# Mamba and FFN block: per-chunk streams for the decay-argument rows, a deeper convolution pipeline with shared buffers, and a second PSUM bank for the early z projection

A Trainium2 kernel in raw Bass, reviewed for correctness before it was run.

## The reference

~~~python
import numpy as np
import jax
import jax.numpy as jnp
def _softmax(x, axis=-1):
    return jax.nn.softmax(x, axis=axis)
def _gelu(x):
    return jax.nn.gelu(x, approximate=True)
def _silu(x):
    return jax.nn.silu(x)
def _sigmoid(x):
    return jax.nn.sigmoid(x)
def _layernorm(x, axis=-1, eps=1e-05):
    m = jnp.mean(x, axis=axis, keepdims=True)
    v = jnp.var(x, axis=axis, keepdims=True)
    return (x - m) / jnp.sqrt(v + eps)
def _scatter_add(tgt, idx, src, axis=0):
    return tgt.at[idx].add(src)
def _segment_sum(src, seg, n):
    return jax.ops.segment_sum(src, seg, n)
kernel_name = 'mk_prb_d1_jaxref_r4_b65854'
def setup_inputs(seed: int=0):
    np.random.seed(seed)
    _w = jnp.asarray
    def _L0_attn_setup():
        import math
        import jax, jax.numpy as jnp
        import numpy as np
        D_MODEL = 512
        EXPAND = 2
        D_INNER = EXPAND * D_MODEL
        HEADDIM = 64
        NHEADS = D_INNER // HEADDIM
        D_STATE = 128
        CHUNK = 64
        D_CONV = 4
        NGROUPS = 1
        X_PROJ_DIM = D_INNER + NHEADS + 2 * NGROUPS * D_STATE
        BATCH, SEQLEN = (2, 1024)
        def segsum(x):
            T = x.shape[-1]
            cs = jnp.cumsum(x, axis=-1)
            ss = cs[..., :, None] - cs[..., None, :]
            mask = jnp.tril(jnp.ones((T, T), dtype=bool))
            return jnp.where(mask, ss, -jnp.inf)
        def ssd(X, A, B, C, block_len):
            b, l = (X.shape[0], X.shape[1])
            g = B.shape[2]
            h = X.shape[2] // g
            c = l // block_len
            X = X.astype(jnp.float32).reshape(b, c, block_len, g, h, HEADDIM)
            B = B.astype(jnp.float32).reshape(b, c, block_len, g, D_STATE)
            C = C.astype(jnp.float32).reshape(b, c, block_len, g, D_STATE)
            A = A.astype(jnp.float32).reshape(b, c, block_len, g, h)
            A = jnp.transpose(A, (0, 3, 4, 1, 2))
            A_cumsum = jnp.cumsum(A, axis=-1)
            L = jnp.exp(segsum(A))
            Y_diag = jnp.einsum('bclgn,bcsgn,bghcls,bcsghp->bclghp', C, B, L, X)
            decay_states = jnp.exp(A_cumsum[..., -1:] - A_cumsum)
            states = jnp.einsum('bclgn,bghcl,bclghp->bcghpn', B, decay_states, X)
            init = jnp.zeros_like(states[:, :1])
            states = jnp.concatenate([init, states], axis=1)
            chunk_A = jnp.pad(A_cumsum[..., -1], ((0, 0), (0, 0), (0, 0), (1, 0)))
            decay_chunk = jnp.exp(segsum(chunk_A))
            new_states = jnp.einsum('bghzc,bcghpn->bzghpn', decay_chunk, states)
            states, final_state = (new_states[:, :-1], new_states[:, -1])
            state_decay_out = jnp.exp(A_cumsum)
            Y_off = jnp.einsum('bclgn,bcghpn,bghcl->bclghp', C, states, state_decay_out)
            Y = (Y_diag + Y_off).reshape(b, l, g * h, HEADDIM)
            final_state = final_state.reshape(b, g * h, HEADDIM, D_STATE)
            return (Y, final_state)
        key = jax.random.key(seed)
        ks = jax.random.split(key, 8)
        s = 0.02
        u = jax.random.uniform(ks[6], (NHEADS,))
        dt0 = jnp.exp(u * (math.log(0.1) - math.log(0.001)) + math.log(0.001))
        inv_dt = dt0 + jnp.log(-jnp.expm1(-dt0))
        dt_std = NHEADS ** (-0.5)
        return {'x': jax.random.normal(ks[0], (BATCH, SEQLEN, D_MODEL), jnp.float32), 'in_proj_w': jax.random.normal(ks[1], (2 * D_INNER, D_MODEL), jnp.float32) * s, 'conv_w': jax.random.normal(ks[2], (D_INNER, D_CONV), jnp.float32) * s, 'conv_b': jnp.zeros((D_INNER,), jnp.float32), 'x_proj_w': jax.random.normal(ks[3], (X_PROJ_DIM, D_INNER), jnp.float32) * s, 'dt_proj_w': jax.random.uniform(ks[4], (NHEADS, NHEADS), jnp.float32, -dt_std, dt_std), 'dt_proj_b': inv_dt, 'A_log': jnp.log(jnp.arange(1, NHEADS + 1, dtype=jnp.float32)), 'D': jnp.ones((NHEADS,), jnp.float32), 'out_proj_w': jax.random.normal(ks[5], (D_MODEL, D_INNER), jnp.float32) * s}
    _L0_attn_in = _L0_attn_setup()
    def _L0_ffn_setup():
        import jax, jax.numpy as jnp
        import numpy as np
        EPS = 1e-08
        def _quantize(w):
            gamma = jnp.mean(jnp.abs(w))
            return jnp.clip(jnp.round(w / (gamma + EPS)), -1.0, 1.0)
        def _bitlinear(x, w):
            return jnp.matmul(x, _quantize(w).T)
        key = jax.random.key(seed)
        k1, k2, k3, k4 = jax.random.split(key, 4)
        d, h = (512, 1408)
        x = jax.random.normal(k1, (4, 512, d), dtype=jnp.float32)
        w1 = jax.random.normal(k2, (h, d), dtype=jnp.float32)
        w2 = jax.random.normal(k3, (h, d), dtype=jnp.float32)
        w3 = jax.random.normal(k4, (d, h), dtype=jnp.float32)
        return {'x': x, 'w1': w1, 'w2': w2, 'w3': w3}
    _L0_ffn_in = _L0_ffn_setup()
    _d = {'L0_attn_x': _L0_attn_in['x'], 'L0_attn_in_proj_w': _L0_attn_in['in_proj_w'], 'L0_attn_conv_w': _L0_attn_in['conv_w'], 'L0_attn_conv_b': _L0_attn_in['conv_b'], 'L0_attn_x_proj_w': _L0_attn_in['x_proj_w'], 'L0_attn_dt_proj_w': _L0_attn_in['dt_proj_w'], 'L0_attn_dt_proj_b': _L0_attn_in['dt_proj_b'], 'L0_attn_A_log': _L0_attn_in['A_log'], 'L0_attn_D': _L0_attn_in['D'], 'L0_attn_out_proj_w': _L0_attn_in['out_proj_w'], 'L0_ffn_w1': _L0_ffn_in['w1'], 'L0_ffn_w2': _L0_ffn_in['w2'], 'L0_ffn_w3': _L0_ffn_in['w3']}
    _x0 = _d['L0_attn_x']
    _d['L0_attn_x'] = jax.random.normal(jax.random.fold_in(jax.random.key(seed), 1), (2, 2048, 512), dtype=_x0.dtype)
    del _x0
    return _d
def reference(L0_attn_x, L0_attn_in_proj_w, L0_attn_conv_w, L0_attn_conv_b, L0_attn_x_proj_w, L0_attn_dt_proj_w, L0_attn_dt_proj_b, L0_attn_A_log, L0_attn_D, L0_attn_out_proj_w, L0_ffn_w1, L0_ffn_w2, L0_ffn_w3):
    def _L0_attn_ref(x, in_proj_w, conv_w, conv_b, x_proj_w, dt_proj_w, dt_proj_b, A_log, D, out_proj_w):
        import math
        import jax, jax.numpy as jnp
        import numpy as np
        D_MODEL = 512
        EXPAND = 2
        D_INNER = EXPAND * D_MODEL
        HEADDIM = 64
        NHEADS = D_INNER // HEADDIM
        D_STATE = 128
        CHUNK = 64
        D_CONV = 4
        NGROUPS = 1
        X_PROJ_DIM = D_INNER + NHEADS + 2 * NGROUPS * D_STATE
        BATCH, SEQLEN = (2, 1024)
        def segsum(x):
            T = x.shape[-1]
            cs = jnp.cumsum(x, axis=-1)
            ss = cs[..., :, None] - cs[..., None, :]
            mask = jnp.tril(jnp.ones((T, T), dtype=bool))
            return jnp.where(mask, ss, -jnp.inf)
        def ssd(X, A, B, C, block_len):
            b, l = (X.shape[0], X.shape[1])
            g = B.shape[2]
            h = X.shape[2] // g
            c = l // block_len
            X = X.astype(jnp.float32).reshape(b, c, block_len, g, h, HEADDIM)
            B = B.astype(jnp.float32).reshape(b, c, block_len, g, D_STATE)
            C = C.astype(jnp.float32).reshape(b, c, block_len, g, D_STATE)
            A = A.astype(jnp.float32).reshape(b, c, block_len, g, h)
            A = jnp.transpose(A, (0, 3, 4, 1, 2))
            A_cumsum = jnp.cumsum(A, axis=-1)
            L = jnp.exp(segsum(A))
            Y_diag = jnp.einsum('bclgn,bcsgn,bghcls,bcsghp->bclghp', C, B, L, X)
            decay_states = jnp.exp(A_cumsum[..., -1:] - A_cumsum)
            states = jnp.einsum('bclgn,bghcl,bclghp->bcghpn', B, decay_states, X)
            init = jnp.zeros_like(states[:, :1])
            states = jnp.concatenate([init, states], axis=1)
            chunk_A = jnp.pad(A_cumsum[..., -1], ((0, 0), (0, 0), (0, 0), (1, 0)))
            decay_chunk = jnp.exp(segsum(chunk_A))
            new_states = jnp.einsum('bghzc,bcghpn->bzghpn', decay_chunk, states)
            states, final_state = (new_states[:, :-1], new_states[:, -1])
            state_decay_out = jnp.exp(A_cumsum)
            Y_off = jnp.einsum('bclgn,bcghpn,bghcl->bclghp', C, states, state_decay_out)
            Y = (Y_diag + Y_off).reshape(b, l, g * h, HEADDIM)
            final_state = final_state.reshape(b, g * h, HEADDIM, D_STATE)
            return (Y, final_state)
        b, l, _ = x.shape
        xz = x @ in_proj_w.T
        x_branch, z_branch = jnp.split(xz, 2, axis=-1)
        xt = jnp.transpose(x_branch, (0, 2, 1))
        kern = conv_w[:, None, :]
        y = jax.lax.conv_general_dilated(xt, kern, window_strides=(1,), padding=[(D_CONV - 1, 0)], dimension_numbers=('NCH', 'OIH', 'NCH'), feature_group_count=D_INNER)
        x_branch = jnp.transpose(y + conv_b[None, :, None], (0, 2, 1))
        x_branch = jax.nn.silu(x_branch)
        proj = x_branch @ x_proj_w.T
        X = proj[..., :D_INNER].reshape(b, l, NHEADS, HEADDIM)
        dt = proj[..., D_INNER:D_INNER + NHEADS]
        Bm = proj[..., D_INNER + NHEADS:D_INNER + NHEADS + NGROUPS * D_STATE].reshape(b, l, NGROUPS, D_STATE)
        Cm = proj[..., D_INNER + NHEADS + NGROUPS * D_STATE:].reshape(b, l, NGROUPS, D_STATE)
        dt = jax.nn.softplus(dt @ dt_proj_w.T + dt_proj_b)
        A = -jnp.exp(A_log)
        X_scaled = X * dt[..., None]
        A_scaled = A[None, None, :] * dt
        Y, _ = ssd(X_scaled, A_scaled, Bm, Cm, CHUNK)
        Y = Y.astype(x.dtype)
        Y = Y + X * D[None, None, :, None]
        Y = Y.reshape(b, l, D_INNER)
        Y = Y * jax.nn.silu(z_branch)
        return Y @ out_proj_w.T
    def _L0_ffn_ref(x, w1, w2, w3):
        import jax, jax.numpy as jnp
        import numpy as np
        EPS = 1e-08
        def _quantize(w):
            gamma = jnp.mean(jnp.abs(w))
            return jnp.clip(jnp.round(w / (gamma + EPS)), -1.0, 1.0)
        def _bitlinear(x, w):
            return jnp.matmul(x, _quantize(w).T)
        x1 = _bitlinear(x, w1)
        x2 = _bitlinear(x, w2)
        hidden = jax.nn.sigmoid(x1) * x2
        return _bitlinear(hidden, w3)
    x = L0_attn_x
    xn = _layernorm(x, axis=-1)
    x = x + _L0_attn_ref(xn, L0_attn_in_proj_w, L0_attn_conv_w, L0_attn_conv_b, L0_attn_x_proj_w, L0_attn_dt_proj_w, L0_attn_dt_proj_b, L0_attn_A_log, L0_attn_D, L0_attn_out_proj_w) + _L0_ffn_ref(xn, L0_ffn_w1, L0_ffn_w2, L0_ffn_w3)
    return x
_drawn_inputs = setup_inputs
def setup_inputs(seed=0):
    import zlib
    import numpy as np
    out = dict(_drawn_inputs(seed))
    spreads = {'L0_attn_conv_b': (0.0, 0.1), 'L0_attn_D': (1.0, 0.2)}
    factors = {}
    for name, (base, spread) in spreads.items():
        noise = np.random.default_rng([zlib.crc32(name.encode()), seed]).standard_normal(out[name].shape)
        drawn = base * np.exp(spread * noise) if base else spread * noise
        out[name] = jnp.asarray(drawn.astype(out[name].dtype))
    for name, factor in factors.items():
        out[name] = (out[name] * factor).astype(out[name].dtype)
    return out
~~~

## The kernel before

This version passed the check below.

Parts that the change does not touch are left out, as marked.

~~~python
from contextlib import ExitStack
import numpy as np
import concourse.bass as bass
from concourse import mybir
ACT = mybir.ActivationFunctionType
ALU = mybir.AluOpType
F32 = mybir.dt.float32
F16 = mybir.dt.float16
BF16 = mybir.dt.bfloat16
FP8 = mybir.dt.float8e4
P = 128
DMA = 16
XN_SCALE = 2.0 ** 5
W_SCALE = 2.0 ** 8
CONV_SCALE = 2.0 ** 7
S_SCALE = 2.0 * CONV_SCALE
Y_SCALE = 2.0 ** 10
XDT_SCALE = 2.0 ** 10
M_SCALE = 2.0 ** 6
HID_SCALE = 2.0 * XN_SCALE
class Token:
    def __init__(self, stream, section, count, earlier=0):
# ... lines 23 to 32 left out
class Program:
    def __init__(self):
        self.queues = {}
        self.section = "setup"
    def step(self, engine, waits, issue, stream=None, apart=False):
        token = stream.mark(self.section) if stream else None
        flat = []
# ... lines 40 to 44 left out
    def play(self, engine, handle, section, block):
        reached = {}
        for waits, issue, stream, apart in self.queues.get((engine, section), []):
            waited = False
            for t in waits:
# ... lines 50 to 58 left out
                for t in ts:
                    per = t.stream.counts["loop"]
                    if t.section == "setup":
                        sem, level = t.stream.sem["setup"], t.count
                        key = (t.stream.name, "setup")
                        if reached.get(key, 0) >= level:
                            continue
                        reached[key] = level
                        handle.wait_ge(sem, level)
                        continue
                    sem, key = t.stream.sem["block"], (t.stream.name, "block")
                    back = t.earlier if t.section == section else 1
                    level = t.count - back * per
                    if reached.get(key, -10 ** 9) >= level:
# ... lines 73 to 78 left out
            made = issue(handle, block)
            if stream is not None:
                made.then_inc(stream.sem["setup" if section == "setup" else "block"], stream.step)
class Slot:
    def __init__(self, program, buffer=None):
        self.program, self.buffer = program, buffer
        self.uses = {"setup": [], "loop": [], "last": []}
    def take(self):
        section = self.program.section
        uses = self.uses[section]
        uses.append([])
        n = len(uses) - 1
        if n:
            assert uses[n - 1], "taken before its last user's readers are known"
# ... lines 93 to 96 left out
        if section == "last":
            return list(last[-1])
        start = self.uses["setup"][-1] if self.uses["setup"] else []
        return [*start, lambda: [t.before() for t in last[-1]]]
    def done(self, *tokens):
        self.uses[self.program.section][-1] += tokens
def mamba_ffn_block(nc, x, w_in, conv_w, conv_b, w_x, w_xdt, w_dt, dt_bias, a_log, d_skip, w_out,
                    w_ffn, ident, mask_neg, upper, cs_lhs, cs_rhs, out):
    batches, seqlen, dm = x.shape
    di = w_in.shape[1] // 2
    heads = w_dt.shape[0]
    hd = di // heads
    ns = (w_x.shape[1] - di) // 2
    fh = (w_ffn.shape[1]) // (3 * dm) * P
# ... lines 111 to 118 left out
    halves = di // half
    hph = half // hd
    hpg = half // P
    assert batches == 2 and ns == P and chunks == 4 and dm == half and heads == 16
    pr = Program()
    ctx = ExitStack()
    with ctx:
        def sem(name):
            return ctx.enter_context(nc.semaphore(name))
        pr.passed = sem("passed")
        def stream(name, step=1):
            return Stream(name, sem(name + "_setup"), sem(name + "_blocks"), step)
        def sb(name, shape, dt=F32, where=ctx):
            return where.enter_context(nc.sbuf_tensor(name, shape, dt))
        pe, act, dve, pool = (stream(n) for n in ("pe", "act", "dve", "pool"))
        st_x = [stream(f"x_in{n}", DMA) for n in range(4)]
        st_res = [stream(f"residual{c}", DMA) for c in range(chunks)]
        st_out = [stream(f"stored{c}", DMA) for c in range(chunks)]
        st_rows = stream("cs_rows", DMA)
        st_small = stream("small", DMA)
        streams = [pe, act, dve, pool, *st_x, *st_res, *st_out, st_rows]
        def on_pe(waits, issue, mark=True, apart=False):
            return pr.step("tensor", waits, issue, pe if mark else None, apart)
        def on_act(waits, issue):
            return pr.step("scalar", waits, issue, act)
        def on_dve(waits, issue, apart=False):
            return pr.step("vector", waits, issue, dve, apart)
        def on_pool(waits, issue, apart=False):
            return pr.step("gpsimd", waits, issue, pool, apart)
        def load(waits, issue, st):
            return pr.step("sync", waits, issue, st)
        win = [sb(f"win_{p}", [P, kd, 2 * di], F16) for p in ("hi", "lo")]
        wx = [sb(f"wx_{p}", [P, ki, w_x.shape[1]], F16) for p in ("hi", "lo")]
        wo = [sb(f"wo_{p}", [P, ki, dm], F16) for p in ("hi", "lo")]
        q12 = sb("q12", [P, 2, kd, fh], FP8)
        q3 = sb("q3", [P, kf, dm], FP8)
        idn = sb("idn", [P, P])
        idb = sb("idb", [P, P], BF16)
        neg = sb("neg", [P, half], BF16)
        upp = sb("upp", [P, P])
        ones = sb("ones", [P, P])
        lhs_cs = sb("lhs_cs", [P, chunks, P], BF16)
        rhs_cs = sb("rhs_cs", [P, heads * P], BF16)
        cw = sb("cw", [P, ki, taps])
        cws = sb("cws", [P, ki])
        cb = sb("cb", [P, ki])
        w2 = [sb(f"w2_{p}", [P, ki, heads], F16) for p in ("hi", "lo")]
        dtb = sb("dtb", [P, heads])
        na = sb("na", [P, heads])
        dsk = sb("dsk", [P, heads])
        mhalf = sb("mhalf", [P, chunks])
        thr = sb("thr", [P, 3])
# ... lines 171 to 173 left out
        banks = [Slot(pr, ctx.enter_context(nc.psum_tensor(f"bank{n}", [P, half], F32)))
# ... lines 175 to 177 left out
        stage = [Slot(pr, sb(f"stage{n}", [P, 2 * di], where=early)) for n in range(stg_n)]
        st_stage = [stream(f"stage{n}", DMA) for n in range(stg_n)]
        ffn = [sb(f"ffn{n}", [P, kd * fh], where=early) for n in range(3)]
        st_ffn = [stream(f"ffn{n}", DMA) for n in range(3)]
        junk = Slot(pr, sb("junk", [P, fh], BF16, where=early))
        below = [Slot(pr, sb(f"below{n}", [P, fh], BF16, where=early)) for n in range(2)]
        asum = sb("asum", [P, 3, kd], where=early)
        tsum = sb("tsum", [P, 3], where=early)
        gam = sb("gam", [P, 3], where=early)
        wdt = sb("wdt", [heads, heads], where=early)
        wxdt = sb("wxdt", [heads, di], where=early)
        small = None
        for dst, src in ((idn, ident), (neg, mask_neg), (upp, upper), (lhs_cs, cs_lhs),
# ... lines 191 to 193 left out
        for dst, src in ((dtb, dt_bias), (na, a_log), (dsk, d_skip)):
            small = load([], lambda e, _, dst=dst, src=src: e.dma_start(
                dst[:], src.unsqueeze(0).to_broadcast([P, heads])), st_small)
        pieces = []
        for k in range(kd):
# ... lines 199 to 232 left out
        t_w2 = on_dve([t_hi], lambda e, _: e.scalar_tensor_tensor(
            out=flat[1], in0=banks[1].buffer[:, 0:ki * heads], scalar=W_SCALE, in1=flat[0],
            op0=ALU.mult, op1=ALU.subtract))
        banks[1].done(t_hi, t_w2)
# ... lines 237 to 244 left out
        free = banks[0].take()
        t_tot = on_pe([t_sum, t_one], lambda e, _: e.matmul(
            banks[0].buffer[:, 0:3], ones[:], tsum[:], start=True, stop=True))
        t_gam = on_dve([t_tot], lambda e, _: e.tensor_scalar(
# ... lines 249 to 252 left out
        for j in range(3):
            for k in range(kd):
                w = ffn[j][:, k * fh:(k + 1) * fh]
                q = q12[:, j, k, :] if j < 2 else q3[:].rearrange("p k n -> p (k n)")[:, k * fh:(k + 1) * fh]
                bl = below[k % 2]
                free = bl.take()
# ... lines 259 to 277 left out
        xt = [sb(f"xt_{p}", [P, kd, tb], F16) for p in ("hi", "lo")]
        raw = [Slot(pr, sb(f"raw{n}", [P, batches, halo + span])) for n in range(2)]
        acc = [Slot(pr, sb(f"acc{n}", [P, tb])) for n in range(2)]
        tnh = [Slot(pr, sb(f"tnh{n}", [P, tb])) for n in range(2)]
        full = [Slot(pr, sb(f"full{n}", [P, tb])) for n in range(2)]
# ... lines 283 to 290 left out
        arena_s, arena_b = Slot(pr), Slot(pr)
        gt = sb("gt", [P, chunks, P])
        gt_s = Slot(pr)
        sml = {n: sb(n, [P, chunks, heads]) for n in
               ("dtv", "dab", "du", "dz", "dq", "dp", "dt", "av", "cs", "ecs", "dst", "dec")}
        ap3 = sb("ap3", [P, chunks, 96])
        cst = sb("cst", [96, tb])
        csp = sb("csp", [96, tb], BF16)
        small_s = Slot(pr)
        xs = [Slot(pr, sb(f"xs{n}", [P, half])) for n in range(2)]
        xdt = Slot(pr, sb("xdt", [P, half]))
        xdp = [sb(f"xdt_{p}", [P, half], F16) for p in ("hi", "lo")]
        xdp_s = Slot(pr)
        xst = Slot(pr, sb("xst", [P, half]))
        yac = [Slot(pr, sb(f"yac{n}", [P, half])) for n in range(2)]
        gate = [Slot(pr, sb(f"gate{n}", [P, half])) for n in range(2)]
        xin = [*yac, *gate]
        edc = [Slot(pr, sb(f"edc{n}", [P, hpg * P])) for n in range(2)]
        mdc = [Slot(pr, [sb(f"mdc{n}_{p}", [P, hpg * P], F16) for p in ("hi", "lo")]) for n in range(4)]
        yt = [sb(f"yt_{p}", [P, ki, P], F16) for p in ("hi", "lo")]
        yt_s = Slot(pr)
        res = [Slot(pr, sb(f"res{c}", [P, dm])) for c in range(chunks)]
        def heads_over(v, h0, n, width):
            return v[:, h0:h0 + n].unsqueeze(2).to_broadcast([P, n, width])
        def by_head(v, width):
            return v.rearrange("p (h d) -> p h d", d=width)
        def rows(dram, c, block):
            b, at = c // (chunks // batches), (c % (chunks // batches)) * P
            if isinstance(block, int):
                return dram[b, block * span + at:block * span + at + P, :]
            return dram[b, bass.ds(block * span + at, P), :]
        def split_passes(a, b):
            return [(a[0], b[0]), (a[0], b[1]), (a[1], b[0])]
        def norm(shift):
            x_tok, seen = [], {}
            def statistics(c):
                if c == 0:
# ... lines 328 to 330 left out
                landed = load([free], lambda e, blk: e.dma_start(
                    s.buffer[:], rows(x, c, blk + shift)), st_x[c])
                t = on_dve([landed, seen["free"]], lambda e, _: e.bn_stats(stats[:, c, :], s.buffer[:]))
                seen["mv", c] = on_dve([t], lambda e, _: e.bn_aggr(mv[:, c, :], stats[:, c, :]), apart=True)
# ... lines 335 to 350 left out
        def turn(x_tok, xt_free):
            for k in range(kd):
                bk = banks[4 + k]
                free = bk.take()
                for c in range(chunks):
                    t_t = on_pe([free, x_tok[c]], lambda e, _, k=k, c=c, bk=bk: e.transpose(
                        bk.buffer[:, c * P:(c + 1) * P], xin[c].buffer[:, k * P:(k + 1) * P], idn[:]),
                        mark=(c == chunks - 1))
# ... lines 359 to 364 left out
            return t_lo
        def body(last):
            xt_ready = [xt_made["loop"]] if last else [xt_first, lambda: [xt_made["loop"].before()]]
            s_free, b_free = arena_s.take(), arena_b.take()
            s_ready = []
            conv = {}
            def in_proj(m):
                bk = banks[4 + m % 4]
                free = bk.take()
                n = 0
                for k in range(kd):
                    for a, b in split_passes(win, xt):
                        n += 1
                        t_mm = on_pe([free, xt_ready] if n == 1 else [],
                                     lambda e, _, k=k, a=a, b=b, n=n: e.matmul(
                                         bk.buffer[:], a[:, k, m * P:(m + 1) * P], b[:, k, :],
                                         start=(n == 1), stop=(n == 3 * kd)),
                                     mark=(n == 3 * kd))
                r, a_, tp = raw[m % 2], acc[m % 2], (xdt, xst)[m % 2]
                r_free, a_free, p_free = r.take(), a_.take(), tp.take()
                ps3 = bk.buffer[:].rearrange("p (b t) -> p b t", b=batches)
                acc3 = a_.buffer[:].rearrange("p (b t) -> p b t", b=batches)
                tp3 = tp.buffer[:].rearrange("p (b t) -> p b t", b=batches)
                t_raw = on_act([t_mm, r_free], lambda e, _: e.activation(
                    r.buffer[:, :, halo:], ps3, ACT.Copy, scale=1.0 / (XN_SCALE * W_SCALE)))
                t_acc = on_act([a_free], lambda e, _: e.activation(
                    a_.buffer[:], bk.buffer[:], ACT.Identity, scale=cws[:, m:m + 1], bias=cb[:, m:m + 1]))
                bk.done(t_acc)
                t_h = on_pool([r_free], lambda e, _: e.tensor_copy(
                    r.buffer[:, :, 0:halo], hal[:, m, :, :]), apart=True)
                t_h2 = on_pool([t_h, t_raw], lambda e, _: e.tensor_copy(
                    hal[:, m, :, :], r.buffer[:, :, span:span + halo]), apart=True)
                t_tap = on_act([t_h, t_raw, p_free], lambda e, _: e.mul(
                    tp3, r.buffer[:, :, halo - 1:halo - 1 + span], cw[:, m, halo - 1:halo]))
                t_add = on_pool([t_acc, t_tap], lambda e, _: e.tensor_tensor(
                    a_.buffer[:], a_.buffer[:], tp.buffer[:], ALU.add))
                tp.done(t_add)
                t_c = t_add
                for j in range(halo - 1):
# ... lines 404 to 406 left out
                r.done(t_c, t_h2, t_tap)
                conv[m] = (a_, t_c)
            def silu(m):
                a_, t_c = conv[m]
                th, fl = tnh[m % 2], full[m % 2]
                th_free, fl_free = th.take(), fl.take()
                t_th = on_act([t_c, th_free], lambda e, _: e.activation(
                    th.buffer[:], a_.buffer[:], ACT.Tanh, scale=0.5 / CONV_SCALE))
                t_f = on_dve([t_th, fl_free], lambda e, _: e.scalar_tensor_tensor(
                    out=fl.buffer[:], in0=th.buffer[:], scalar=1.0, in1=a_.buffer[:],
                    op0=ALU.add, op1=ALU.mult))
                a_.done(t_f)
                th.done(t_f)
                t_hi = on_pool([t_f, s_free], lambda e, _: e.tensor_scalar(
                    s_parts[0][:, m, :], fl.buffer[:], 1.0, 0.0, ALU.mult, ALU.add), apart=True)
                conv[m] = (fl, t_hi)
            def silu_rest(m):
                fl, t_hi = conv[m]
                t_lo = on_dve([t_hi, s_free], lambda e, _: e.tensor_tensor(
                    s_parts[1][:, m, :], fl.buffer[:], s_parts[0][:, m, :], ALU.subtract))
                fl.done(t_lo)
                s_ready.append(t_lo)
            for m in range(ki + 2):
                if m < ki:
                    in_proj(m)
                if 1 <= m <= ki:
                    silu(m - 1)
                if m >= 2:
                    silu_rest(m - 2)
            order = [0, 2, 1, 3]
            units = [(c, hf) for c in order for hf in range(halves)]
            gates, xes = {}, {}
            def project_z(u):
                c, hf = units[u]
                bz = banks[1]
                free = bz.take()
                n = 0
                for k in range(kd):
                    for a, b in split_passes(xt, win):
                        n += 1
                        t_z = on_pe([free], lambda e, _, k=k, a=a, b=b, n=n: e.matmul(
                            bz.buffer[:], a[:, k, c * P:(c + 1) * P],
                            b[:, k, di + hf * half:di + (hf + 1) * half],
                            start=(n == 1), stop=(n == 3 * kd)), mark=(n == 3 * kd))
                g_, th = gate[u % 2], tnh[u % 2]
                g_free, th_free = g_.take(), th.take()
                t_th = on_act([t_z, th_free], lambda e, _: e.activation(
                    th.buffer[:], bz.buffer[:], ACT.Tanh, scale=0.5 / (XN_SCALE * W_SCALE)))
                t_gz = on_dve([t_th, g_free], lambda e, _: e.scalar_tensor_tensor(
                    out=g_.buffer[:], in0=th.buffer[:], scalar=1.0, in1=bz.buffer[:],
                    op0=ALU.add, op1=ALU.mult))
                bz.done(t_gz)
                th.done(t_gz)
                gates[u] = (g_, t_gz)
            project_z(0)
            project_z(1)
            def project(bk, col, width):
                free = bk.take()
                n = 0
                for k in range(ki):
                    for a, b in split_passes(wx, s_parts):
                        n += 1
                        t = on_pe([free, s_ready[k]], lambda e, _, k=k, a=a, b=b, n=n: e.matmul(
                            bk.buffer[0:width, :], a[:, k, col:col + width], b[:, k, :],
                            start=(n == 1), stop=(n == 3 * ki)), mark=(n == 3 * ki))
# ... lines 472 to 475 left out
            for c in range(chunks):
                n = 0
                for k in range(ki):
                    for a, b in split_passes(s_parts, w2):
                        n += 1
                        t_dp = on_pe([free, s_ready[k]], lambda e, _, c=c, k=k, a=a, b=b, n=n: e.matmul(
                            banks[2].buffer[:, c * heads:(c + 1) * heads], a[:, k, c * P:(c + 1) * P],
                            b[:, k, :], start=(n == 1), stop=(n == 3 * ki)),
                            mark=(c == chunks - 1 and n == 3 * ki))
# ... lines 485 to 488 left out
            t1 = on_dve([t_dp, sm_free], lambda e, _: e.scalar_tensor_tensor(
                out=sml["dtv"][:], scalar=unscale, op0=ALU.mult, op1=ALU.add,
                in0=banks[2].buffer[:, 0:chunks * heads].rearrange("p (c h) -> p c h", h=heads),
                in1=dtb[:].unsqueeze(1).to_broadcast([P, chunks, heads])))
            banks[2].done(t1)
            t2 = on_dve([t1], lambda e, _: e.scalar_tensor_tensor(
# ... lines 495 to 509 left out
            t_av = on_dve([t_dtf], lambda e, _: e.tensor_tensor(
                sml["av"][:], sml["dt"][:], na[:].unsqueeze(1).to_broadcast([P, chunks, heads]), ALU.mult))
            for j in range(3):
                t_ap = on_dve([t_av, sm_free], lambda e, _, j=j: e.tensor_copy(
                    ap3[:, :, 32 * j:32 * j + heads], sml["av"][:]))
            t_c = project(banks[4], di + ns, ns)
            t_ct = on_act([t_c], lambda e, _: e.mul(ct, banks[4].buffer[:], unscale))
            banks[4].done(t_ct)
            free = banks[5].take()
            w = chunks * heads
            on_pe([free, t_av], lambda e, _: e.matmul(
                banks[5].buffer[:, 0:w], upp[:], v["av"], start=True, stop=True), mark=False)
            t_cs = on_pe([], lambda e, _: e.matmul(
                banks[5].buffer[:, w:2 * w], ones[:], v["av"], start=True, stop=True))
            free = banks[6].take()
            for c in range(chunks):
                t_cst = on_pe([free, t_ap], lambda e, _, c=c: e.matmul(
                    banks[6].buffer[0:96, c * P:(c + 1) * P], ap3[:, c, :], upp[:],
                    start=True, stop=True), mark=(c == chunks - 1))
            t_e1 = on_act([t_cs, sm_free], lambda e, _: e.activation(v["ecs"], banks[5].buffer[:, 0:w], ACT.Exp))
            t_e2 = on_act([], lambda e, _: e.activation(v["dec"], banks[5].buffer[:, w:2 * w], ACT.Exp))
            t_e3 = on_dve([t_cs, t_e2, sm_free], lambda e, _: e.tensor_copy(v["cs"], banks[5].buffer[:, 0:w]))
            t_e3 = on_dve([t_e3], lambda e, _: e.tensor_tensor(
                v["cs"], banks[5].buffer[:, w:2 * w], v["cs"], ALU.subtract))
            banks[5].done(t_e1, t_e2, t_e3)
            t_e3 = on_act([t_e3], lambda e, _: e.activation(v["dst"], v["cs"], ACT.Exp))
            decays = [t_e1, t_e2, t_e3, t_dtf]
            q0, q1, q2 = (slice(32 * j, 32 * j + 32) for j in range(3))
            t_f = on_dve([t_cst, sm_free], lambda e, _: e.tensor_copy(cst[:], banks[6].buffer[0:96, :]))
            banks[6].done(t_f)
            t_p = on_dve([t_f], lambda e, _: e.tensor_copy(csp[:], cst[:]))
            t_f = on_dve([t_p], lambda e, _: e.tensor_tensor(cst[q1, :], cst[q1, :], csp[q1, :], ALU.subtract))
            t_f = on_dve([t_f], lambda e, _: e.tensor_tensor(cst[q2, :], cst[q2, :], csp[q2, :], ALU.subtract))
            t_p = on_dve([t_f], lambda e, _: e.tensor_copy(csp[q1, :], cst[q1, :]))
            t_p = on_dve([t_p], lambda e, _: e.tensor_copy(csp[q2, :], cst[q2, :]))
            t_f = on_dve([t_p], lambda e, _: e.tensor_tensor(cst[q2, :], cst[q2, :], csp[q2, :], ALU.subtract))
            t_p = on_dve([t_f], lambda e, _: e.tensor_copy(csp[q2, :], cst[q2, :]))
            t_l = on_dve([t_p, sm_free], lambda e, _: e.tensor_scalar(
                lhs_cs[0:96, :, :].rearrange("p c t -> p (c t)"), csp[:], -1.0, None, ALU.mult))
            for j in range(3):
                for c in range(chunks):
                    r0 = 96 + 3 * c + j
                    t_r = load([t_p, sm_free], lambda e, _, j=j, c=c, r0=r0: e.dma_start(
                        rhs_cs[r0:r0 + 1, :], csp[32 * j:32 * j + heads, c * P:(c + 1) * P]), st_rows)
            args_ready = [t_l, t_r]
            free = banks[2].take()
            for c in range(chunks):
                t_t = on_pe([t_bt, free], lambda e, _, c=c: e.transpose(
                    banks[2].buffer[:, c * P:(c + 1) * P], bt[:, c * P:(c + 1) * P], idn[:]),
                    mark=(c == chunks - 1))
            t_bk = on_act([t_t], lambda e, _: e.copy(btok, banks[2].buffer[:]))
            banks[2].done(t_bk)
            free = banks[3].take()
            for c in range(chunks):
                t_g = on_pe([t_ct, t_bt, free], lambda e, _, c=c: e.matmul(
                    banks[3].buffer[:, c * P:(c + 1) * P], bt[:, c * P:(c + 1) * P],
                    ct[:, c * P:(c + 1) * P], start=True, stop=True), mark=(c == chunks - 1))
            g_free = gt_s.take()
            t_gt = on_act([t_g, g_free], lambda e, _: e.copy(gt[:].rearrange("p c t -> p (c t)"), banks[3].buffer[:]))
            banks[3].done(t_gt)
            def project_x(u):
                c, hf = units[u]
                bx = banks[0]
                free = bx.take()
                n = 0
                for k in range(ki):
                    for a, b in split_passes(s_parts, wx):
                        n += 1
                        t_x = on_pe([free, s_ready[k]], lambda e, _, k=k, a=a, b=b, n=n: e.matmul(
                            bx.buffer[:], a[:, k, c * P:(c + 1) * P], b[:, k, hf * half:(hf + 1) * half],
                            start=(n == 1), stop=(n == 3 * ki)), mark=(n == 3 * ki))
# ... lines 581 to 583 left out
                bx.done(t_xs)
                h0 = hf * hph
                d_free, e_free, p_free = xdt.take(), xst.take(), xdp_s.take()
                t_xd = on_dve([t_xs, t_dtf, d_free], lambda e, _: e.tensor_tensor(
                    by_head(xdt.buffer[:], hd), by_head(x_.buffer[:], hd),
                    heads_over(sml["dt"][:, c, :], h0, hph, hd), ALU.mult))
                t_sk = on_pool([t_xd], lambda e, _: e.tensor_tensor(
                    by_head(x_.buffer[:], hd), by_head(x_.buffer[:], hd),
                    heads_over(dsk[:], h0, hph, hd), ALU.mult))
                t_xe = on_pool([t_xd, decays, e_free], lambda e, _: e.tensor_tensor(
                    by_head(xst.buffer[:], hd), by_head(xdt.buffer[:], hd),
                    heads_over(sml["dst"][:, c, :], h0, hph, hd), ALU.mult))
                t_hi = on_act([t_xd, p_free], lambda e, _: e.mul(xdp[0][:], xdt.buffer[:], XDT_SCALE))
                t_lo = on_dve([t_hi, p_free], lambda e, _: e.scalar_tensor_tensor(
                    out=xdp[1][:], in0=xdt.buffer[:], scalar=XDT_SCALE, in1=xdp[0][:],
                    op0=ALU.mult, op1=ALU.subtract))
                xdt.done(t_xe, t_lo)
                xes[u] = (x_, t_x, t_sk, t_xe, t_lo)
            def decay(u):
                c, hf = units[u]
                out_ = []
                for g in range(hph // hpg):
                    h0 = hf * hph + g * hpg
                    bk, ed, md = banks[2 + g], edc[g], mdc[2 * (u % 2) + g]
                    free = bk.take()
                    on_pe([free, args_ready], lambda e, _, h0=h0, bk=bk: e.matmul(
                        bk.buffer[:], lhs_cs[:, c, :], rhs_cs[:, h0 * P:(h0 + hpg) * P],
                        start=True, stop=False), mark=False)
                    t_a = on_pe([], lambda e, _, bk=bk: e.matmul(
                        bk.buffer[:], idb[:], neg[:], start=False, stop=True))
                    e_free, m_free = ed.take(), md.take()
                    t_e = on_act([t_a, e_free], lambda e, _, bk=bk, ed=ed: e.activation(
                        ed.buffer[:], bk.buffer[:], ACT.Exp))
                    bk.done(t_e)
                    t_m = on_dve([t_e, t_gt], lambda e, _, ed=ed: e.tensor_tensor(
                        by_head(ed.buffer[:], P), by_head(ed.buffer[:], P),
                        gt[:, c, :].unsqueeze(1).to_broadcast([P, hpg, P]), ALU.mult))
                    out_.append((ed, md, t_m, m_free))
                made = []
                for ed, md, t_m, m_free in out_:
                    t_hi = on_act([t_m, m_free], lambda e, _, ed=ed, md=md: e.mul(
                        md.buffer[0][:], ed.buffer[:], M_SCALE))
                    made.append((md, on_dve([t_hi, m_free], lambda e, _, ed=ed, md=md: e.scalar_tensor_tensor(
                        out=md.buffer[1][:], in0=ed.buffer[:], scalar=M_SCALE, in1=md.buffer[0][:],
# ... lines 628 to 630 left out
            def before_chunk(u):
                c, hf = units[u]
                b, h0, bo = c // (chunks // batches), hf * hph, banks[5]
                st = state[b][:, hf * half:(hf + 1) * half]
                free = bo.take()
                t_o = on_pe([free, state_ready[b][hf]], lambda e, _: e.matmul(
                    bo.buffer[:], ct[:, c * P:(c + 1) * P], st, start=True, stop=True))
                t_sd = on_pool([t_o, decays], lambda e, _: e.tensor_tensor(
                    by_head(st, hd), by_head(st, hd),
                    heads_over(sml["dec"][:, c, :], h0, hph, hd), ALU.mult))
                y_ = yac[u % 2]
                y_free = y_.take()
                t_1 = on_dve([t_o, decays, y_free], lambda e, _: e.tensor_tensor(
                    by_head(y_.buffer[:], hd), by_head(bo.buffer[:], hd),
                    heads_over(sml["ecs"][:, c, :], h0, hph, hd), ALU.mult))
                bo.done(t_1)
                return st, t_sd, y_, t_1
            def scan(u, mats, from_state):
# ... lines 649 to 655 left out
                for h in range(hph):
                    md, t_m = mats[h // hpg]
                    for n, (a, v_) in enumerate(split_passes(md.buffer, xdp)):
                        t_y = on_pe([free, t_m, t_xp], lambda e, _, h=h, a=a, v_=v_, n=n: e.matmul(
                            by.buffer[:, h * hd:(h + 1) * hd], a[:, (h % hpg) * P:(h % hpg + 1) * P],
                            v_[:, h * hd:(h + 1) * hd], start=(n == 0), stop=(n == 2)),
# ... lines 662 to 665 left out
                free = bs.take()
                t_s = on_pe([free, t_xe, t_bk], lambda e, _: e.matmul(
                    bs.buffer[:], btok[:, c * P:(c + 1) * P], xst.buffer[:], start=True, stop=True))
                xst.done(t_s)
                t_2 = on_pool([t_1, t_sk], lambda e, _: e.tensor_tensor(
                    y_.buffer[:], y_.buffer[:], x_.buffer[:], ALU.add))
# ... lines 672 to 781 left out
            def ffn_parts(m):
                fl, t_f = mids[m]
                hid_free = [s_free, b_free if (m + 1) * 2 * tb > after_s else []]
                hid_free = hid_free[0] + hid_free[1]
                t_hi = on_act([t_f, hid_free], lambda e, _: e.copy(hid[:, m, 0, :], fl.buffer[:]))
# ... lines 787 to 789 left out
                h_ready.append(t_lo)
            between, x_tok = ([], []) if last else norm(1)
            for m in range(kf):
                t_2 = ffn_up(m)
# ... lines 794 to 806 left out
            for c in range(chunks):
# ... lines 808 to 810 left out
                for m in range(kf):
                    for p in range(2):
                        n += 1
                        t_p = on_pe([free, h_ready[m]], lambda e, _, m=m, p=p, c=c, bk=bk, n=n: e.matmul(
                            bk.buffer[:], hid[:, m, p, c * P:(c + 1) * P], q3[:, m, :],
                            start=(n == 1), stop=(n == 2 * kf)), mark=(n == 2 * kf), apart=True)
                r = res[c]
                t_r = on_dve([t_p, attn[c]], lambda e, _, r=r, bk=bk: e.scalar_tensor_tensor(
                    out=r.buffer[:], in0=bk.buffer[:], scalar=1.0 / HID_SCALE, in1=r.buffer[:],
                    op0=ALU.mult, op1=ALU.add))
                bk.done(t_r)
                stored = load([t_r], lambda e, blk, r=r, c=c: e.dma_start(rows(out, c, blk), r.buffer[:]), st_out[c])
                r.done(stored)
            arena_s.done(t_p)
            arena_b.done(t_p)
        xt_made, state_made = {}, {}
        engines = ("tensor", "scalar", "vector", "gpsimd", "sync")
        for name in engines:
            pr.step(name, set_up, lambda e, _: None)
        t_z = on_dve([], lambda e, _: e.memset(ap3[:], 0.0))
        steps, x_tok = norm(0)
        for step in steps:
            step()
        xt_first = turn(x_tok, [])
        pr.section = "loop"
        body(False)
        pr.section = "last"
        body(True)
        finals = [t for s in st_out for t in [Token(s, "last", s.counts["last"])]]
        pr.step("sync", finals, lambda e, _: None)
        credit = {"tensor": [pe], "scalar": [act], "vector": [dve], "gpsimd": [pool],
                  "sync": [*st_x, *st_res, *st_out, st_rows]}
        block = ctx.enter_context(nc.Block())
        def emit(name):
            def run(eng):
                for s in credit[name]:
                    if s.counts["loop"]:
                        eng.sem_inc(s.sem["block"], s.counts["loop"])
                pr.play(name, eng, "setup", 0)
                with eng.Fori(0, nb - 1) as i:
                    pr.play(name, eng, "loop", i)
                pr.play(name, eng, "last", nb - 1)
            return run
        block.tensor(emit("tensor"))
        block.scalar(emit("scalar"))
        block.vector(emit("vector"))
        block.gpsimd(emit("gpsimd"))
        block.sync(emit("sync"))
def kernel(**inputs):
    import concourse.bacc as bacc
# ... lines 861 to 863 left out
    def tiles(w):
        n, k = w.shape
        return np.ascontiguousarray(w.T.reshape(k // P, P, n).transpose(1, 0, 2).reshape(P, -1))
    heads, chunks = 16, 4
    w_x = get("L0_attn_x_proj_w")
    di = w_x.shape[1]
# ... lines 870 to 873 left out
    mask_neg = np.tile(np.where(l_ < s_, -1e30, 0.0), (1, 4)).astype(bf16)
    upper = (s_ <= l_).astype(np.float32)
    cs_lhs = np.zeros((P, chunks, P), bf16)
    cs_rhs = np.zeros((P, heads, P), bf16)
    for c in range(chunks):
        cs_lhs[96 + 3 * c:99 + 3 * c, c, :] = 1
    for j in range(3):
        for h in range(heads):
            cs_rhs[32 * j + h, h, :] = 1
    arrays = {
# ... lines 884 to 886 left out
        "conv_b": np.ascontiguousarray(get("L0_attn_conv_b").reshape(ki, P).T),
        "w_x": np.ascontiguousarray(np.concatenate([w_x[:di], w_x[di + heads:]]).T),
        "w_xdt": np.ascontiguousarray(w_x[di:di + heads]),
        "w_dt": np.ascontiguousarray(get("L0_attn_dt_proj_w").T),
        "dt_bias": get("L0_attn_dt_proj_b"),
# ... lines 892 to 898 left out
        "cs_lhs": cs_lhs,
        "cs_rhs": cs_rhs.reshape(P, heads * P),
    }
    nc = bacc.Bacc("TRN2", target_bir_lowering=False, num_devices=1, dynamic_dma_scratch_size=1024)
    args = [nc.dram_tensor(n, a.shape, mybir.dt.from_np(a.dtype), kind="ExternalInput").ap()
            for n, a in arrays.items()]
    out = nc.dram_tensor("out", arrays["x"].shape, F32, kind="ExternalOutput").ap()
# ... lines 906 to 908 left out
~~~

## The change

The change shortens stalls in the loop body. The twelve small DMAs that place cumulative-sum rows into `rhs_cs` are issued chunk by chunk in processing order, each chunk on its own semaphore stream, so that the first decay matmuls start when their own chunk's rows have landed. The convolution gets four accumulator buffers by borrowing the two `edc` slots, which are idle in that phase, and SiLU runs one step further behind the input projection. The second z projection moves to bank 0 so that it need not wait for bank 1 to be evacuated.

~~~diff
--- before.py
+++ after.py
@@ -133,11 +133,11 @@
         pe, act, dve, pool = (stream(n) for n in ("pe", "act", "dve", "pool"))
         st_x = [stream(f"x_in{n}", DMA) for n in range(4)]
         st_res = [stream(f"residual{c}", DMA) for c in range(chunks)]
         st_out = [stream(f"stored{c}", DMA) for c in range(chunks)]
-        st_rows = stream("cs_rows", DMA)
+        st_rows = [stream(f"cs_rows{c}", DMA) for c in range(chunks)]
         st_small = stream("small", DMA)
-        streams = [pe, act, dve, pool, *st_x, *st_res, *st_out, st_rows]
+        streams = [pe, act, dve, pool, *st_x, *st_res, *st_out, *st_rows]
         def on_pe(waits, issue, mark=True, apart=False):
             return pr.step("tensor", waits, issue, pe if mark else None, apart)
         def on_act(waits, issue):
             return pr.step("scalar", waits, issue, act)
@@ -305,8 +305,9 @@
         yac = [Slot(pr, sb(f"yac{n}", [P, half])) for n in range(2)]
         gate = [Slot(pr, sb(f"gate{n}", [P, half])) for n in range(2)]
         xin = [*yac, *gate]
         edc = [Slot(pr, sb(f"edc{n}", [P, hpg * P])) for n in range(2)]
+        acc += edc
         mdc = [Slot(pr, [sb(f"mdc{n}_{p}", [P, hpg * P], F16) for p in ("hi", "lo")]) for n in range(4)]
         yt = [sb(f"yt_{p}", [P, ki, P], F16) for p in ("hi", "lo")]
         yt_s = Slot(pr)
         res = [Slot(pr, sb(f"res{c}", [P, dm])) for c in range(chunks)]
@@ -379,9 +380,9 @@
                                      lambda e, _, k=k, a=a, b=b, n=n: e.matmul(
                                          bk.buffer[:], a[:, k, m * P:(m + 1) * P], b[:, k, :],
                                          start=(n == 1), stop=(n == 3 * kd)),
                                      mark=(n == 3 * kd))
-                r, a_, tp = raw[m % 2], acc[m % 2], (xdt, xst)[m % 2]
+                r, a_, tp = raw[m % 2], acc[m % len(acc)], (xdt, xst)[m % 2]
                 r_free, a_free, p_free = r.take(), a_.take(), tp.take()
                 ps3 = bk.buffer[:].rearrange("p (b t) -> p b t", b=batches)
                 acc3 = a_.buffer[:].rearrange("p (b t) -> p b t", b=batches)
                 tp3 = tp.buffer[:].rearrange("p (b t) -> p b t", b=batches)
@@ -425,21 +426,21 @@
                 t_lo = on_dve([t_hi, s_free], lambda e, _: e.tensor_tensor(
                     s_parts[1][:, m, :], fl.buffer[:], s_parts[0][:, m, :], ALU.subtract))
                 fl.done(t_lo)
                 s_ready.append(t_lo)
-            for m in range(ki + 2):
+            for m in range(ki + 3):
                 if m < ki:
                     in_proj(m)
-                if 1 <= m <= ki:
-                    silu(m - 1)
-                if m >= 2:
-                    silu_rest(m - 2)
+                if 2 <= m < ki + 2:
+                    silu(m - 2)
+                if m >= 3:
+                    silu_rest(m - 3)
             order = [0, 2, 1, 3]
             units = [(c, hf) for c in order for hf in range(halves)]
             gates, xes = {}, {}
             def project_z(u):
                 c, hf = units[u]
-                bz = banks[1]
+                bz = banks[0 if u == 1 else 1]
                 free = bz.take()
                 n = 0
                 for k in range(kd):
                     for a, b in split_passes(xt, win):
@@ -545,14 +546,15 @@
             t_f = on_dve([t_p], lambda e, _: e.tensor_tensor(cst[q2, :], cst[q2, :], csp[q2, :], ALU.subtract))
             t_p = on_dve([t_f], lambda e, _: e.tensor_copy(csp[q2, :], cst[q2, :]))
             t_l = on_dve([t_p, sm_free], lambda e, _: e.tensor_scalar(
                 lhs_cs[0:96, :, :].rearrange("p c t -> p (c t)"), csp[:], -1.0, None, ALU.mult))
-            for j in range(3):
-                for c in range(chunks):
+            args_ready = {}
+            for c in order:
+                for j in range(3):
                     r0 = 96 + 3 * c + j
                     t_r = load([t_p, sm_free], lambda e, _, j=j, c=c, r0=r0: e.dma_start(
-                        rhs_cs[r0:r0 + 1, :], csp[32 * j:32 * j + heads, c * P:(c + 1) * P]), st_rows)
-            args_ready = [t_l, t_r]
+                        rhs_cs[r0:r0 + 1, :], csp[32 * j:32 * j + heads, c * P:(c + 1) * P]), st_rows[c])
+                args_ready[c] = [t_l, t_r]
             free = banks[2].take()
             for c in range(chunks):
                 t_t = on_pe([t_bt, free], lambda e, _, c=c: e.transpose(
                     banks[2].buffer[:, c * P:(c + 1) * P], bt[:, c * P:(c + 1) * P], idn[:]),
@@ -605,9 +607,9 @@
                 for g in range(hph // hpg):
                     h0 = hf * hph + g * hpg
                     bk, ed, md = banks[2 + g], edc[g], mdc[2 * (u % 2) + g]
                     free = bk.take()
-                    on_pe([free, args_ready], lambda e, _, h0=h0, bk=bk: e.matmul(
+                    on_pe([free, args_ready[c]], lambda e, _, h0=h0, bk=bk: e.matmul(
                         bk.buffer[:], lhs_cs[:, c, :], rhs_cs[:, h0 * P:(h0 + hpg) * P],
                         start=True, stop=False), mark=False)
                     t_a = on_pe([], lambda e, _, bk=bk: e.matmul(
                         bk.buffer[:], idb[:], neg[:], start=False, stop=True))
@@ -838,9 +840,9 @@
         body(True)
         finals = [t for s in st_out for t in [Token(s, "last", s.counts["last"])]]
         pr.step("sync", finals, lambda e, _: None)
         credit = {"tensor": [pe], "scalar": [act], "vector": [dve], "gpsimd": [pool],
-                  "sync": [*st_x, *st_res, *st_out, st_rows]}
+                  "sync": [*st_x, *st_res, *st_out, *st_rows]}
         block = ctx.enter_context(nc.Block())
         def emit(name):
             def run(eng):
                 for s in credit[name]:
~~~

## The check

The check is the build for the chip, then a run in the instruction-level simulator with its race detector on. The run must end, and the outputs must be finite and agree with the reference within bounds. The ways it can end:

A. it passes
B. a data race: two accesses to the same memory (SBUF, PSUM or DRAM) that nothing orders, a PSUM bank conflict among them
C. a semaphore race: a wait that different increments can meet, or an increment or clear that is not ordered with a wait and can change what the wait sees
D. deadlock or hang: instructions wait on each other for ever, whether the build finds the cycle, the simulator stops, or the run times out
E. NaN or inf turns up in an output or on the way
F. wrong values: finite, but they differ from the reference by more than the check allows
G. a read of memory that was never written or still holds another tile's data, or an access out of bounds
H. the build refuses the kernel: no space, an operand or instruction that the hardware rules do not allow, or a check of the builder such as low-precision accumulation
I. the chip stops the program with an error

## The review, before the run

**Convolution pipeline.** `acc += edc` puts the same `Slot` objects in both lists, so use through either name goes through one `take`/`done` history. With `half` = 512, `hpg` = 4 and an `edc` buffer is [P, 512] fp32, the size of an `acc` buffer (`tb` = 4·128).
- `in_proj(m)` takes `acc[m % 4]`. Its previous user is m−4, whose `a_.done(t_f)` is recorded in iteration m−2, so the assertion in `take` holds.
- `t_f` follows `t_th`, which follows `t_c`, so it closes every access to the buffer. The first `ed.take()` in `decay` therefore waits for the convolution's last reader.
- In the other direction, the shown DVE split in `decay` waits for the ACT copy `t_hi`. The next trip's `a_free` should cover both, provided the omitted lines record it as done.

**SiLU lag.** `range(ki + 3)` runs `silu` for 0..ki−1 and `silu_rest` for 0..ki−1. `full[m % 2]` and `tnh[m % 2]` are taken in iteration m+2. `silu_rest(m-2)` ran in iteration m+1, so its `done` is known. `raw`, `xdt` and `xst` are released inside `in_proj`. Safe.

**Bank 0 for u == 1.** `bz.take()` and `bz.done(t_gz)` bracket it, and `t_gz` waits for the ACT reader `t_th`. Later users of bank 0, `project_x` among them, take the same slot. No bank conflict.

**Deadlock.** Each wait names a token already created in emission order or one from an earlier trip. The reordering makes no cycle.

**Semaphores.** Each `st_rows[c]` gets three DMAs, 48 per trip, and the kept `t_r` is the third, so the wait needs the full count. `streams` and `credit` both unpack the new list. The six extra semaphores fit.

**Decay rows: the place deserving the least trust.** `args_ready[c] = [t_l, t_r]` covers the three rows 96+3c..98+3c. The matmul in `decay` reads more than that:

`bk.buffer[:], lhs_cs[:, c, :], rhs_cs[:, h0 * P:(h0 + hpg) * P]`

Its moving operand spans all 128 partitions, including rows 96..107 of all four chunks. The ones in `cs_lhs` select a chunk only arithmetically; the other rows are still read and multiplied by zero.

Each DMA writes `rhs_cs[r0:r0 + 1, :]`, the whole 2048-column row, so the columns overlap for every `h0`. Issue order is chunk 0, 2, 1, 3:
- Units 0 and 1 (c = 0) wait for rows 96–98 while nine DMAs to rows 99–107 may be in flight.
- Units 2 and 3 (c = 2) leave the six rows of chunks 1 and 3 unordered.
- The row waits of units 4 and 5 (c = 1) do not cover rows 105–107.
- Only units 6 and 7 have waited on all four row streams.

Nothing else supplies the edge for units 0 to 3. `t_l` is a DVE token that depends on `t_p`, which the DMAs also wait for; it says nothing about their completion. No other visible consumer waits on `st_rows`. The Trainium skill's "DMA: Bandwidth & Descriptors" says that only the full completion count shows data has landed, and that nothing orders DMAs across engines. Issue order on the sync queue therefore does not help either.

The old `args_ready` waited for the last of twelve DMAs on one stream, level 192, which did order the whole operand.

**Numerics.** `rhs_cs` is fully loaded in setup and stale rows are finite, so zero weights hide an early read. Wrong values or NaN are unlikely. The race detector, however, sees a PE read of bytes that an unordered DMA writes.

**Cross-trip reuse.** The row DMAs wait for `sm_free`. By the last unit PE has waited for all four streams, so the next trip's overwrite appears ordered.

A 7%, B 86%, C 2%, D 1%, E 0.5%, F 1%, G 1%, H 1%, I 0.5%

Forecast: B

## The result

The version failed with a data race.

~~~text
RaceCondition: Single-core race (core 0)
READ(rhs_cs) without proper synchronization with prior op WRITE(rhs_cs) that updates cs_rows2_blocks to 64, but this READ only waited on cs_rows2_blocks >= 0. The prior op is SDMA packets on HWDGE queue of SP (qSPDynamicHW) engines 0,1,2,3,4,5,6,7,8,9,10,11,12,13,14,15 (#42 on engine 0).
Prior Instruction I-6108 :  SP DMACopy out=[dt.bfloat16@rhs_cs_set+208896:[[2048, 1], [128, 16], [1, 128]]] in=[dt.bfloat16@csp_set+256:[[512, 16], [1, 1], [1, 128]]] queue=qSPDynamicHW mode=Copy oob_is_err=True cce_op=AluOpType.bypass single_packet=False ant_dge_precooked=False  update:S[cs_rows2_blocks]+=16
Current Instruction I-498 :  PE Matmult wait:S[cs_rows0_blocks]>=R[PE_tmp_495] out=[dt.float32@bank2_set:[[512, 128], [1, 512]]] in=[dt.bfloat16@rhs_cs_set:[[2048, 128], [1, 512]], dt.bfloat16@lhs_cs_set:[[512, 128], [1, 128]]] start_tensor_calc=True stop_tensor_calc=False tile_size=(128, 128) tile_position=(0, 0) 
~~~

## The repair

A later version passed the same check. Against the failing version:

~~~diff
--- before.py
+++ after.py
@@ -128,21 +128,21 @@
         pr.passed = sem("passed")
         def stream(name, step=1):
             return Stream(name, sem(name + "_setup"), sem(name + "_blocks"), step)
         def sb(name, shape, dt=F32, where=ctx):
             return where.enter_context(nc.sbuf_tensor(name, shape, dt))
         pe, act, dve, pool = (stream(n) for n in ("pe", "act", "dve", "pool"))
         st_x = [stream(f"x_in{n}", DMA) for n in range(4)]
         st_res = [stream(f"residual{c}", DMA) for c in range(chunks)]
         st_out = [stream(f"stored{c}", DMA) for c in range(chunks)]
-        st_rows = [stream(f"cs_rows{c}", DMA) for c in range(chunks)]
+        st_rows = stream("cs_rows", DMA)
         st_small = stream("small", DMA)
-        streams = [pe, act, dve, pool, *st_x, *st_res, *st_out, *st_rows]
+        streams = [pe, act, dve, pool, *st_x, *st_res, *st_out, st_rows]
         def on_pe(waits, issue, mark=True, apart=False):
             return pr.step("tensor", waits, issue, pe if mark else None, apart)
         def on_act(waits, issue):
             return pr.step("scalar", waits, issue, act)
         def on_dve(waits, issue, apart=False):
             return pr.step("vector", waits, issue, dve, apart)
         def on_pool(waits, issue, apart=False):
             return pr.step("gpsimd", waits, issue, pool, apart)
         def load(waits, issue, st):
@@ -541,25 +541,24 @@
             t_p = on_dve([t_f], lambda e, _: e.tensor_copy(csp[:], cst[:]))
             t_f = on_dve([t_p], lambda e, _: e.tensor_tensor(cst[q1, :], cst[q1, :], csp[q1, :], ALU.subtract))
             t_f = on_dve([t_f], lambda e, _: e.tensor_tensor(cst[q2, :], cst[q2, :], csp[q2, :], ALU.subtract))
             t_p = on_dve([t_f], lambda e, _: e.tensor_copy(csp[q1, :], cst[q1, :]))
             t_p = on_dve([t_p], lambda e, _: e.tensor_copy(csp[q2, :], cst[q2, :]))
             t_f = on_dve([t_p], lambda e, _: e.tensor_tensor(cst[q2, :], cst[q2, :], csp[q2, :], ALU.subtract))
             t_p = on_dve([t_f], lambda e, _: e.tensor_copy(csp[q2, :], cst[q2, :]))
             t_l = on_dve([t_p, sm_free], lambda e, _: e.tensor_scalar(
                 lhs_cs[0:96, :, :].rearrange("p c t -> p (c t)"), csp[:], -1.0, None, ALU.mult))
-            args_ready = {}
-            for c in order:
+            for c in range(chunks):
                 for j in range(3):
                     r0 = 96 + 3 * c + j
                     t_r = load([t_p, sm_free], lambda e, _, j=j, c=c, r0=r0: e.dma_start(
-                        rhs_cs[r0:r0 + 1, :], csp[32 * j:32 * j + heads, c * P:(c + 1) * P]), st_rows[c])
-                args_ready[c] = [t_l, t_r]
+                        rhs_cs[r0:r0 + 1, :], csp[32 * j:32 * j + heads, c * P:(c + 1) * P]), st_rows)
+            args_ready = [t_l, t_r]
             free = banks[2].take()
             for c in range(chunks):
                 t_t = on_pe([t_bt, free], lambda e, _, c=c: e.transpose(
                     banks[2].buffer[:, c * P:(c + 1) * P], bt[:, c * P:(c + 1) * P], idn[:]),
                     mark=(c == chunks - 1))
             t_bk = on_act([t_t], lambda e, _: e.copy(btok, banks[2].buffer[:]))
             banks[2].done(t_bk)
             free = banks[3].take()
             for c in range(chunks):
@@ -602,19 +601,19 @@
                 xdt.done(t_xe, t_lo)
                 xes[u] = (x_, t_x, t_sk, t_xe, t_lo)
             def decay(u):
                 c, hf = units[u]
                 out_ = []
                 for g in range(hph // hpg):
                     h0 = hf * hph + g * hpg
                     bk, ed, md = banks[2 + g], edc[g], mdc[2 * (u % 2) + g]
                     free = bk.take()
-                    on_pe([free, args_ready[c]], lambda e, _, h0=h0, bk=bk: e.matmul(
+                    on_pe([free, args_ready], lambda e, _, h0=h0, bk=bk: e.matmul(
                         bk.buffer[:], lhs_cs[:, c, :], rhs_cs[:, h0 * P:(h0 + hpg) * P],
                         start=True, stop=False), mark=False)
                     t_a = on_pe([], lambda e, _, bk=bk: e.matmul(
                         bk.buffer[:], idb[:], neg[:], start=False, stop=True))
                     e_free, m_free = ed.take(), md.take()
                     t_e = on_act([t_a, e_free], lambda e, _, bk=bk, ed=ed: e.activation(
                         ed.buffer[:], bk.buffer[:], ACT.Exp))
                     bk.done(t_e)
                     t_m = on_dve([t_e, t_gt], lambda e, _, ed=ed: e.tensor_tensor(
@@ -835,19 +834,19 @@
             step()
         xt_first = turn(x_tok, [])
         pr.section = "loop"
         body(False)
         pr.section = "last"
         body(True)
         finals = [t for s in st_out for t in [Token(s, "last", s.counts["last"])]]
         pr.step("sync", finals, lambda e, _: None)
         credit = {"tensor": [pe], "scalar": [act], "vector": [dve], "gpsimd": [pool],
-                  "sync": [*st_x, *st_res, *st_out, *st_rows]}
+                  "sync": [*st_x, *st_res, *st_out, st_rows]}
         block = ctx.enter_context(nc.Block())
         def emit(name):
             def run(eng):
                 for s in credit[name]:
                     if s.counts["loop"]:
                         eng.sem_inc(s.sem["block"], s.counts["loop"])
                 pr.play(name, eng, "setup", 0)
                 with eng.Fori(0, nb - 1) as i:
                     pr.play(name, eng, "loop", i)
~~~

## Which parts matter

Each of these was run through the same check:

- the repair without its part at lines 550 to 551 (from `args_ready = {}`) of the failing version: passed the check
- the repair without its part at lines 611 to 611 (from `on_pe([free, args_ready[c]], lambda e, _, h0=h0, bk=bk: e.matmul(`) of the failing version: was refused by the build ("IndexError: list index out of range /   line 907, in kernel: mamba_ffn_block(nc, *args, out) /   line 837, in mamba_ffn_block: body(False)")

## Why

**The fault.** The wait covers one chunk's rows, while the instruction reads all rows. The failing version records `args_ready[c] = [t_l, t_r]`, where `t_r` is the third DMA on `st_rows[c]`. The first matmul in `decay` waits with `on_pe([free, args_ready[c]], ...`. Its operands are `lhs_cs[:, c, :]` and `rhs_cs[:, h0 * P:(h0 + hpg) * P]`, both over all 128 partitions. Rows 96 to 107 of `rhs_cs` hold three rows for each of four chunks, and each DMA writes one full row. So each of these first matmuls reads bytes that all twelve DMAs write, but the wait for chunk 0 orders only three of them.

**The message decoded.**
- The write starts at element 208896. With a row step of 2048 this is row 102 = 96 + 3·2 + 0, so c = 2 and j = 0. The source offset `csp_set+256` agrees, being 2·128.
- The read is `rhs_cs_set:[[2048, 128], [1, 512]]` from offset 0, so h0 = 0 and the read spans 128 partitions. `lhs_cs_set` is also at offset 0, so c = 0. The output is `bank2_set`, so g = 0. This is unit 0, the first unit in `order = [0, 2, 1, 3]`.
- Its row wait is on `cs_rows0_blocks`, which is chunk 0's stream. On `cs_rows2_blocks` the checker finds only `>= 0`, so no wait reached it.
- The value 64 fits a start credit of 48 (three DMAs of 16, if `counts["loop"]` counts in steps) plus the first DMA's 16. The `Stream` class is left out, so this reading is likely rather than proved.

Nothing else supplies the edge. `t_l` is a DVE instruction that waits for `t_p`. The DMAs wait for the same token, so `t_l` says nothing about their completion. Issue order on the sync queue does not supply it either, since the other chunks' DMAs are issued after chunk 0's.

**What the repair does.** It returns to one stream: `st_rows = stream("cs_rows", DMA)`, all twelve DMAs on it, `args_ready = [t_l, t_r]` after both loops, and a wait on `args_ready` without an index. Twelve increments of 16 make 192 per trip. The semaphore can reach the level of the twelfth DMA only when all twelve have completed. Every row the matmul reads is then ordered, so this is a cure and not a silencing of the check.

**What does not matter.**
- The run without the part at lines 550 to 551 kept `for c in order:` and passed. Issuing the rows in processing order is harmless, and the last DMA is chunk 3's either way.
- The run without the part at line 611 was refused with an `IndexError`. `args_ready[c]` with c = 2 indexes a list of two. This shows that the index must go once `args_ready` is a list; it says nothing about the race.
- `acc += edc`, the longer SiLU lag and bank 0 for `u == 1` are untouched by the repair, and the repaired version passes with them.

**Not settled.** Keeping four streams and making each `decay` wait for all four `t_r` tokens should also order the read; it was not run. The edits to the stream declaration, `streams` and `credit` were not tried separately. The message reports one race, so the other units are argued from the code only.

## On a chip

The early read can happen on a chip too, because nothing there orders the other chunks' row DMAs before the matmul, but by the code it should not change the result. `cs_lhs` has zeros for other chunks in rows 96 to 107, and `rhs_cs` is, as it seems, loaded from `cs_rhs` in setup (that part of the load list is left out), so finite stale or new rows are multiplied by zero. That rests on the code alone, and nothing shown says what a read during the write returns.

## The review in hindsight

The review named the fault and chose the right letter. The deciding step was to compare the wait with the operand's full extent rather than with the rows that matter arithmetically: "The ones in `cs_lhs` select a chunk only arithmetically; the other rows are still read and multiplied by zero." It then listed by unit which rows the row waits left out. The tool's pair, unit 0 against a row of chunk 2, is among the nine DMAs it counted for units 0 and 1.

It also ruled out the two edges that might have saved the change, `t_l` and the sync queue's order. It cleared the convolution, the SiLU lag and bank 0, and all three stayed in the version that passed.

One line could have been argued more firmly. The cross-trip reuse was closed with "appears ordered" by way of `sm_free`, whose lines are left out. The printed code gives the same order: the row DMAs wait for `t_p`, which follows `t_cst`, and `t_cst` comes after the earlier trip's decay matmuls on the PE. The forecast did not depend on it.

## What to carry to other kernels

When a single wait is split into per-part waits, compare each new wait with everything its consumer's access pattern reads, not with the part whose values count. A matmul reads every partition of its operands, those with zero weight included, so a DMA into any of those rows needs an order against it. Issue order on one queue is no substitute: the Trainium skill's page "DMA: Bandwidth & Descriptors" gives only the full completion count as proof that data has landed.
